# A change to a kernel

A Trainium2 kernel in Tile for eight cores. Each change is traced through the code before it is run; then its result is given, and at the end why.

## The inputs

From the reference program:

~~~python
kernel_name = 'mk_adj_preln_d1_adj_r2_3ef6f4'
~~~

The reference program's inputs, by name, type and shape, before any split over the cores:

~~~text
x: bfloat16 [2048, 512]
adj: bfloat16 [2048, 2048]
L0_gnn_W1: bfloat16 [512, 64]
L0_gnn_W2: bfloat16 [64, 64]
L0_gnn_W3: bfloat16 [512, 64]
L0_gnn_U1_0: bfloat16 [512, 512]
L0_gnn_U1_1: bfloat16 [512, 512]
L0_gnn_U2_0: bfloat16 [512, 512]
L0_gnn_U2_1: bfloat16 [512, 512]
L0_gnn_gamma: bfloat16 [512]
L0_gnn_beta: bfloat16 [512]
~~~

## The kernel

This version passes the check below.

~~~python
import math
from concourse import mybir
from concourse.libnrt import PhysicalAddress, get_dma_mask_from_physical, logical_to_physical_core_id
from concourse.masks import make_identity
F32 = mybir.dt.float32
BF16 = mybir.dt.bfloat16
ALU = mybir.AluOpType
ACTF = mybir.ActivationFunctionType
AX = mybir.AxisListType
N = 2048
D = 512
DA = 64
EPS = 1e-5
NIT = 10
NE = 7
ND = 1408
NC = 1536
FLOOR = 0.0999 / N
KW = 130
GROUPS = [list(range(8))]
def input_shard_spec():
    rows = (("core_a", "core_b", "hbm"), None)
    return {"x": rows, "adj": rows}
def kernel(tc, ins, outs):
    nc = tc.nc
    x, adj, out = ins["x"], ins["adj"], outs[0]
    V, S, G, T = nc.vector, nc.scalar, nc.gpsimd, nc.tensor
    SYNC = mybir.DependencyInfo(mybir.DependencyClass.Sync, mybir.DependencyReason.DATA)
    E = mybir.EngineType
    with (
        tc.sbuf_pool(name="const", bufs=1) as cp,
        tc.sbuf_pool(name="work", bufs=2) as wp,
        tc.sbuf_pool(name="tiny", bufs=4) as tp,
        tc.psum_pool(name="psL", bufs=3) as psL,
        tc.psum_pool(name="psT", bufs=2) as psT,
        tc.manual_schedule(engines={E.PE, E.DVE, E.Activation, E.Pool}),
    ):
        def acc_tile(shape):
            return psL.tile(shape, F32, name="pl")
        def tr_tile(shape, dt=BF16):
            return psT.tile(shape, dt, name="pt")
        S.preload_act_table_set("natural_log_exp_and_others")
        warm_src = cp.tile([128, 512], BF16, name="warm_src")
        V.memset(warm_src[:], 0.0)
        x_sb = cp.tile([128, 2, D], BF16, name="x_sb")
        for t in range(2):
            nc.sync.dma_start(out=x_sb[:, t, :], in_=x[t * 128 : (t + 1) * 128, :])
        W1 = cp.tile([128, 4, DA], BF16, name="W1")
        WKQ = cp.tile([128, 4, 2 * DA], BF16, name="WKQ")
        W2 = cp.tile([DA, DA], BF16, name="W2")
        nc.sync.dma_start(out=WKQ[:, :, :DA], in_=ins["L0_gnn_W3"][:, :].rearrange("(k p) m -> p k m", p=128))
        nc.sync.dma_start(out=W1[:], in_=ins["L0_gnn_W1"][:, :].rearrange("(k p) m -> p k m", p=128))
        nc.sync.dma_start(out=W2[:], in_=ins["L0_gnn_W2"][:, :])
        adj_sb = cp.tile([128, 2, N], BF16, name="adj_sb")
        for t in range(2):
            nc.sync.dma_start(out=adj_sb[:, t, :], in_=adj[t * 128 : (t + 1) * 128, :])
        gam = cp.tile([128, D], BF16, name="gam")
        bet = cp.tile([128, D], BF16, name="bet")
        ident = cp.tile([128, 128], BF16, name="ident")
        make_identity(nc, ident[:])
        eps_t = cp.tile([128, 1], F32, name="eps_t")
        G.memset(eps_t[:], EPS)
        ones = cp.tile([128, 128], BF16, name="ones")
        G.memset(ones[:], 1.0)
        oF = [[cp.tile([128, m, D], BF16, name="oF%d%d" % (t, m)) for m in (3, 4)] for t in range(2)]
        for o in oF[0] + oF[1]:
            G.memset(o[:], 0.0)
        def warm(src, count, wid=512):
            if count < 1:
                return
            pt = acc_tile([128, 512])
            for _ in range(count):
                T.matmul(pt[:, :wid], lhsT=src[:, :128], rhs=src[:, :wid], start=True, stop=True)
        def copy(eng, dst, src):
            if eng == "v":
                V.tensor_copy(out=dst, in_=src)
            else:
                S.activation(out=dst, in_=src, func=ACTF.Copy)
        def gather(dst, src, pat):
            with tc.collective(replica_groups=GROUPS, shared_outs=[dst], sems=1) as cc:
                (recv,) = cc.sems
                inc = cc.remote_dma_broadcast_einops(dst, src, remote_sem=recv, repeat=pat)
                cc.wait_inc(recv, inc, acquire=[dst])
        def rstd_of(mv, tag):
            rstd = wp.tile([128, 1], F32, name="rstd_" + tag)
            S.activation(out=rstd[:], in_=mv[:, 1:2], func=ACTF.Ln, bias=eps_t[:], scale=1.0)
            S.activation(out=rstd[:], in_=rstd[:], func=ACTF.Exp, scale=-0.5)
            return rstd
        warm(warm_src, 9)
        h = cp.tile([128, 2, D], BF16, name="h")
        hT = cp.tile([128, 4, 256], BF16, name="hT")
        w1t = cp.tile([DA, 4, 128], BF16, name="w1t")
        def bn(src, tag):
            st = wp.tile([128, 6], F32, name="st_" + tag)
            V.bn_stats(out=st[:], in_=src)
            return st
        def aggr(st, tag):
            mv = wp.tile([128, 2], F32, name="mv_" + tag)
            V.bn_aggr(out=mv[:], in_=st[:])
            return mv
        mv0 = aggr(bn(x_sb[:, 0, :], "a"), "a")
        mv1 = aggr(bn(x_sb[:, 1, :], "a"), "a")
        rstd0 = rstd_of(mv0, "a")
        rstd1 = rstd_of(mv1, "a")
        hn = wp.tile([128, D], BF16, name="hn")
        V.tensor_scalar(out=hn[:], in0=x_sb[:, 0, :], scalar1=mv0[:, 0:1], scalar2=rstd0[:], op0=ALU.subtract, op1=ALU.mult)
        nmr = wp.tile([128, 1], F32, name="nmr")
        V.tensor_scalar(out=nmr[:], in0=mv1[:, 0:1], scalar1=rstd1[:], scalar2=-1.0, op0=ALU.mult, op1=ALU.mult)
        V.tensor_scalar(out=h[:, 0, :], in0=hn[:], scalar1=0.0, scalar2=None, op0=ALU.max)
        S.activation(out=h[:, 1, :], in_=x_sb[:, 1, :], func=ACTF.Relu, scale=rstd1[:], bias=nmr[:])
        pw = tr_tile([DA, 4, 128])
        for k in range(4):
            T.transpose(pw[:, k, :], W1[:, k, :], ident[:])
        copy("v", w1t[:], pw[:])
        def transp(src2, dst, t):
            pt = tr_tile([128, 4, 128])
            for k in range(4):
                T.transpose(pt[:, k, :], src2[:, t, k * 128 : (k + 1) * 128], ident[:])
            return lambda eng: copy(eng, dst[:, :, t * 128 : (t + 1) * 128], pt[:])
        def proj(lo, eng):
            dst = cp.tile([DA, 256], BF16, name="pj%d" % lo)
            pk = acc_tile([DA, 256])
            for k in range(4):
                T.matmul(pk[:], lhsT=WKQ[:, k, lo : lo + DA], rhs=hT[:, k, :], start=(k == 0), stop=(k == 3))
            copy(eng, dst[:], pk[:])
            return dst
        adjT = cp.tile([128, 16, 256], BF16, name="adjT")
        def adj_block(t, b, eng):
            pt = tr_tile([128, 4, 128])
            for k in range(4):
                j = b * 4 + k
                T.transpose(pt[:, k, :], adj_sb[:, t, j * 128 : (j + 1) * 128], ident[:])
            copy(eng, adjT[:, b * 4 : b * 4 + 4, t * 128 : (t + 1) * 128], pt[:])
        warm(warm_src, 1)
        transp(h, hT, 0)("v")
        pw2 = acc_tile([128, 4, DA])
        for k in range(4):
            T.matmul(pw2[:, k, :], lhsT=w1t[:, k, :], rhs=W2[:], start=True, stop=True)
        copy("v", WKQ[:, :, DA:], pw2[:])
        transp(h, hT, 1)("s")
        kt = cp.tile([DA, 2, 128], BF16, name="kt")
        KT0 = [cp.tile([DA, 8, 128], BF16, name="KT0%d" % t) for t in range(2)]
        def key(t):
            pk = acc_tile([DA, 128])
            for k in range(4):
                T.matmul(pk[:], lhsT=WKQ[:, k, :DA], rhs=hT[:, k, t * 128 : (t + 1) * 128], start=(k == 0), stop=(k == 3))
            copy("v", kt[:, t, :], pk[:])
        hF = cp.tile([128, 16, D], BF16, name="hF")
        kqF = cp.tile([128, 16, KW], BF16, name="kqF")
        shared = [KT0[0][:], KT0[1][:], hF[:], kqF[:]]
        first_cc = tc.collective(replica_groups=GROUPS, shared_outs=shared, sems=4)
        cc = first_cc.__enter__()
        def share(i, src, pat):
            inc = cc.remote_dma_broadcast_einops(shared[i], src, remote_sem=cc.sems[i], repeat=pat)
            cc.wait_inc(cc.sems[i], inc, acquire=[shared[i]])
        key(0)
        share(0, kt[:, 0, :], "R p f -> S p R f")
        adj_block(0, 0, "s")
        key(1)
        share(1, kt[:, 1, :], "R p f -> S p R f")
        share(2, h[:], "R p t d -> S p (R t) d")
        adj_block(0, 1, "s")
        qt = proj(DA, "v")
        adj_block(0, 2, "v")
        adj_block(0, 3, "s")
        kq = cp.tile([128, 2, KW], BF16, name="kq")
        G.memset(kq[:], 1.0)
        lnf = cp.tile([128, 2], F32, name="lnf")
        G.memset(lnf[:, 0:1], 0.5 * math.log(FLOOR))
        G.memset(lnf[:, 1:2], math.log(FLOOR))
        tab = cp.tile([128, 2, NIT + 1], F32, name="tab")
        for n in range(NIT):
            G.memset(tab[:, 0, n : n + 1], 0.5 ** (n + 1))
            G.memset(tab[:, 1, n : n + 1], -(0.5 ** (n + 1)))
        G.memset(tab[:, 0, NIT : NIT + 1], 0.5 ** NIT)
        G.memset(tab[:, 1, NIT : NIT + 1], 0.0)
        def rows_kq(t, e):
            pk = tr_tile([128, 128], F32)
            for k in range(4):
                T.matmul(pk[:], lhsT=hT[:, k, t * 128 : (t + 1) * 128], rhs=WKQ[:, k, :], start=(k == 0), stop=(k == 3))
            copy(e, kq[:, t, :128], pk[:])
        def half_logits(qt, t, rhs):
            pl = acc_tile([128, 1024])
            for b in range(2):
                T.matmul(pl[:, b * 512 : (b + 1) * 512], lhsT=qt[:, t * 128 : (t + 1) * 128], rhs=rhs(b), start=True, stop=True)
            return pl
        class Row:
            def __init__(self, key, whole=False):
                self.whole = whole
                self.P = cp.tile([128, N], BF16, name="P" + key[1])
                self.mx = wp.tile([128, 2], F32, name="mx")
                self.f = wp.tile([128, 1], F32, name="f")
                self.nm = [None, None]
                self.ss = wp.tile([128, 2], F32, name="ss")
                self.stot = wp.tile([128, 1], F32, name="stot")
                self.w = wp.tile([128, 1], F32, name="w")
                self.fac = wp.tile([128, 2, NIT + 1], F32, name="fac")
                self.df = wp.tile([128, NIT + 1], F32, name="df")
                self.th = wp.tile([128, 1], F32, name="th")
                self.lim = wp.tile([128, 1], F32, name="lim")
                self.half = [None, None]
            def max(self, c):
                r = V.reduce_max(out=self.mx[:, c : c + 1], in_=self.half[c][:], axis=AX.X)
                if self.whole and not c:
                    return r
                self.nm[c] = wp.tile([128, 1], F32, name="nm%d" % c)
                return V.tensor_scalar(out=self.nm[c][:], in0=self.mx[:, c : c + 1], scalar1=self.mx[:, 0:1], scalar2=-1.0, op0=ALU.max, op1=ALU.mult)
            def exp(self, c):
                if c and not self.whole:
                    S.activation(out=self.f[:], in_=self.mx[:, 0:1], func=ACTF.Exp, bias=self.nm[1][:], scale=1.0)
                S.activation(out=self.P[:, c * 1024 : (c + 1) * 1024], in_=self.half[c][:], func=ACTF.Exp,
                             bias=self.nm[1 if self.whole else c][:], scale=1.0, accum_out=self.ss[:, c : c + 1])
            def rescale(self):
                V.tensor_scalar(out=self.P[:, :1024], in0=self.P[:, :1024], scalar1=self.f[:], scalar2=None, op0=ALU.mult)
            def start(self):
                scale = 1.0 if self.whole else self.f[:]
                S.activation(out=self.w[:], in_=self.ss[:, 0:1], func=ACTF.Ln, scale=scale, bias=self.ss[:, 1:2])
                S.activation(out=self.th[:], in_=self.w[:], func=ACTF.Exp, scale=0.5, bias=lnf[:, 0:1])
            def factors(self):
                S.activation(out=self.w[:], in_=self.w[:], func=ACTF.Identity, scale=1.0, bias=lnf[:, 1:2])
                S.activation(out=self.fac[:], in_=tab[:], func=ACTF.Exp, scale=self.w[:])
            def limits(self):
                if self.whole:
                    G.tensor_tensor(out=self.stot[:], in0=self.ss[:, 0:1], in1=self.ss[:, 1:2], op=ALU.add)
                else:
                    G.tensor_scalar(out=self.stot[:], in0=self.ss[:, 0:1], scalar1=self.f[:], scalar2=self.ss[:, 1:2], op0=ALU.mult, op1=ALU.add)
                G.tensor_scalar(out=self.lim[:], in0=self.stot[:], scalar1=0.1, scalar2=None, op0=ALU.mult)
                G.tensor_tensor(out=self.df[:], in0=self.fac[:, 1, :], in1=self.fac[:, 0, :], op=ALU.subtract)
            def act(self, nd=ND):
                self.nd = nd
                self.rl = tp.tile([128, 1], F32, name="rl")
                self.sg = tp.tile([128, 1], F32, name="sg")
                ja = wp.tile([128, N - 1280], BF16, name="ja")
                jb = wp.tile([128, N - 1280], BF16, name="jb")
                S.activation(out=jb[:, : N - nd], in_=self.P[:, nd:], func=ACTF.Sign, bias=self.th[:], scale=-1.0, accum_out=self.sg[:])
                S.activation(out=ja[:, : N - nd], in_=self.P[:, nd:], func=ACTF.Relu, bias=self.th[:], scale=-1.0, accum_out=self.rl[:])
                u = tp.tile([128, 1], F32, name="u")
                G.tensor_scalar(out=u[:], in0=self.sg[:], scalar1=float(N - nd), scalar2=self.th[:], op0=ALU.add, op1=ALU.mult)
                self.u2 = tp.tile([128, 1], F32, name="u2")
                G.tensor_scalar(out=self.u2[:], in0=u[:], scalar1=-0.5, scalar2=self.lim[:], op0=ALU.mult, op1=ALU.add)
            def dve(self, cols):
                jv = wp.tile([128, N], BF16, name="jv")
                self.dr = tp.tile([128, 1], F32, name="dr")
                V.scalar_tensor_tensor(out=jv[:, :cols], in0=self.P[:, :cols], scalar=self.th[:], in1=self.P[:, :cols],
                                       op0=ALU.is_lt, op1=ALU.mult, accum_out=self.dr[:])
            def act_count(self, keep=False):
                self.sg = tp.tile([128, 1], F32, name="sg")
                self.room = tp.tile([128, 1], F32, name="room")
                self.jb = jb = cp.tile([128, 512], BF16, name="jw%d" % keep) if keep else wp.tile([128, N - 1280], BF16, name="jb")
                S.activation(out=jb[:, : N - NC], in_=self.P[:, NC:], func=ACTF.Sign, bias=self.th[:], scale=-1.0, accum_out=self.sg[:])
            def act_room(self):
                S.activation(out=self.room[:], in_=self.sg[:], func=ACTF.Identity, bias=self.goal[:], scale=-0.5)
            def dve_sum(self, op, dst):
                jv = wp.tile([128, N], BF16, name="jv")
                V.tensor_scalar(out=jv[:, :NC], in0=self.P[:, :NC], scalar1=self.th[:], scalar2=None, op0=op, op1=ALU.add, accum_out=dst[:])
            def turn(self, n):
                col = lambda name: tp.tile([128, 1], F32, name=name)
                c1, ld, m1 = col("c1"), col("ld"), col("m1")
                self.act(NC)
                self.dve_sum(ALU.is_lt, c1)
                V.tensor_scalar(out=ld[:], in0=c1[:], scalar1=-float(NC), scalar2=self.th[:], op0=ALU.add, op1=ALU.mult)
                self.dve_sum(ALU.min, m1)
                yield
                sg, room = self.sg, col("room")
                G.tensor_scalar(out=room[:], in0=self.rl[:], scalar1=ld[:], scalar2=self.u2[:], op0=ALU.subtract, op1=ALU.add)
                self.dr = m1
                self.upd(n, room)
                s, g, rt = col("s"), col("g"), col("rt")
                self.goal = col("goal")
                yield
                V.tensor_scalar(out=g[:], in0=sg[:], scalar1=0.5, scalar2=c1[:], op0=ALU.mult, op1=ALU.add)
                V.tensor_tensor(out=s[:], in0=room[:], in1=m1[:], op=ALU.subtract)
                yield
                V.reciprocal(out=rt[:], in_=self.th[:])
                V.tensor_scalar(out=self.goal[:], in0=s[:], scalar1=rt[:], scalar2=g[:], op0=ALU.mult, op1=ALU.add)
            def count(self):
                self.dr = tp.tile([128, 1], F32, name="dr")
                self.dve_sum(ALU.is_lt, self.dr)
            def slack(self):
                u3 = tp.tile([128, 1], F32, name="u3")
                G.tensor_tensor(out=u3[:], in0=self.u2[:], in1=self.rl[:], op=ALU.add)
                return u3
            def upd(self, n, room, eng=G):
                q = tp.tile([128, 1], F32, name="q")
                eng.tensor_scalar(out=q[:], in0=self.dr[:], scalar1=room[:], scalar2=self.df[:, n + 1 : n + 2], op0=ALU.is_le, op1=ALU.mult)
                eng.tensor_scalar(out=self.th[:], in0=q[:], scalar1=self.fac[:, 0, n + 1 : n + 2], scalar2=self.th[:], op0=ALU.add, op1=ALU.mult)
        class Filler:
            def __init__(self, gen):
                self.gen, self.pend, self.cols = gen(self), [], ND
            def later(self, d, fn, cols=ND):
                p = [d, fn, cols]
                self.pend.append(p)
                return p
            def done(self, p):
                while any(p is o for o in self.pend):
                    yield 1
            def slot(self):
                for p in self.pend:
                    p[0] -= 1
                due = [p for p in self.pend if p[0] <= 0]
                self.pend = [p for p in self.pend if p[0] > 0]
                self.cols = max([p[2] for p in due], key=lambda c: abs(c - ND), default=ND)
                for p in due:
                    p[1]()
                if self.gen is not None and next(self.gen, 0) == 0:
                    self.gen = None
            def flush(self):
                while self.gen is not None or self.pend:
                    self.slot()
        def step(r, n, fill=None, hot=False, acted=False):
            nd = fill.cols if fill is not None else ND
            if n < NE - 1:
                if not acted:
                    r.act(nd)
                r.dve(nd)
                r.upd(n, r.slack())
            elif n < NE:
                r.rest = r.turn(n)
                next(r.rest)
                next(r.rest)
            else:
                r.act_count(hot)
                if n == NE:
                    next(r.rest)
                    if r.whole:
                        next(r.rest, None)
                r.count()
                if n == NE and not r.whole:
                    next(r.rest, None)
                r.act_room()
                if r.whole or n < NIT - 1:
                    r.upd(n, r.room)
            if fill is not None:
                fill.slot()
                if hot:
                    warm(r.jb, hot)
        def search(rows, fill, level):
            a, b = rows
            a.dve(N)
            a.upd(0, a.lim, V)
            b.start()
            a.act(1728)
            b.factors()
            fill.cols = 1728
            step(a, 1, fill, acted=True)
            b.limits()
            fill.cols = 1536
            for n in range(NIT - 1):
                if n == NIT - 2:
                    level(True)
                step(b, n, fill)
                if n + 2 < NIT:
                    step(a, n + 2, fill, 9 if n + 4 == NIT else 0)
            fill.flush()
        def mm(po, AT, t, X, at, js, first=0, last=15):
            for j in js:
                T.matmul(po, lhsT=AT[:, j, t * 128 : (t + 1) * 128], rhs=X[:, at(j), :], start=(j == first), stop=(j == last))
        def halves(b, ca, cb, heat, first, own):
            ca.compare(0)
            ca.compare(1)
            ca.product(0)
            step(b, NIT - 1)
            ca.product(1)
            warm(warm_src, heat)
            cb.level()
            ca.compare(2)
            ca.compare(3)
            ca.product(2)
            ca.product(3)
            warm(warm_src, heat - 1)
            cb.spread()
            own()
            cb.compare(0)
            cb.compare(1)
            cb.product(0)
            first()
            cb.compare(2)
            cb.product(1)
            cb.compare(3)
            cb.product(2)
            cb.product(3)
        class Cut:
            def __init__(self, r, AT, t, po, X, sums=None):
                self.ms = {}
                self.r, self.AT, self.t, self.po, self.X, self.sums = r, AT, t, po, X, sums
            def level(self, decide=False):
                r = self.r
                self.pt = pt = tr_tile([128, 128], F32)
                dg = [wp.tile([128, 128], BF16, name="dg%d" % i) for i in range(1 + decide)]
                if decide:
                    two = [wp.tile([128, 128], BF16, name="two%d" % i) for i in range(2)]
                    V.tensor_scalar(out=two[0][:], in0=ident[:], scalar1=r.th[:], scalar2=None, op0=ALU.mult)
                    V.tensor_scalar(out=two[1][:], in0=ident[:], scalar1=r.th[:], scalar2=r.fac[:, 0, NIT : NIT + 1], op0=ALU.mult, op1=ALU.mult)
                    for i, op in enumerate((ALU.is_le, ALU.is_gt)):
                        V.scalar_tensor_tensor(out=dg[i][:], in0=r.dr[:].to_broadcast([128, 128]), scalar=r.room[:], in1=two[i][:], op0=op, op1=ALU.mult)
                else:
                    S.activation(out=dg[0][:], in_=ident[:], func=ACTF.Copy, scale=r.th[:])
                for i, d in enumerate(dg):
                    T.matmul(pt[:], lhsT=ones[:], rhs=d[:], start=(i == 0), stop=(i == decide))
                if decide:
                    warm(warm_src, 3)
            def spread(self, eng="s"):
                self.thb = wp.tile([128, 128], BF16, name="thb")
                copy(eng, self.thb[:], self.pt[:])
            def part(self, c):
                return self.AT[:, c * 4 : c * 4 + 4, self.t * 128 : (self.t + 1) * 128]
            def compare(self, c):
                self.ms[c] = wp.tile([128, 4, 128], BF16, name="m")
                V.tensor_tensor(out=self.ms[c][:], in0=self.part(c), in1=self.thb[:].unsqueeze(1).to_broadcast([128, 4, 128]), op=ALU.is_ge)
            def product(self, c):
                V.tensor_tensor(out=self.part(c), in0=self.ms[c][:], in1=self.part(c), op=ALU.mult)
                self.mul(c)
            def mul(self, c):
                mm(self.po, self.AT, self.t, self.X, at1, range(4 * c, 4 * c + 4))
                if self.sums is not None:
                    for j in range(4 * c, 4 * c + 4):
                        T.matmul(self.sums, lhsT=self.AT[:, j, self.t * 128 : (self.t + 1) * 128], rhs=ones[:, 0:1], start=(j == 0), stop=(j == 15))
        at0 = lambda j: j
        at1 = lambda j: (j % 8) * 2 + j // 8
        def prep(r, early=None):
            a, b = r
            a.exp(1)
            a.rescale()
            a.start()
            a.factors()
            a.limits()
            last = b.max(1)
            if early is not None:
                early()
            b.exp(0)
            b.exp(1)
            return last
        ra, rb = Row("00"), Row("01", True)
        k0 = lambda t: (lambda b: KT0[t][:, 4 * b : 4 * b + 4, :])
        ra.half[0] = half_logits(qt, 0, k0(0))
        adj_block(1, 0, "s")
        adj_block(1, 1, "s")
        ra.half[1] = half_logits(qt, 0, k0(1))
        rb.half[0] = half_logits(qt, 1, k0(0))
        adj_block(1, 2, "s")
        ra.max(0)
        ra.exp(0)
        rows_kq(0, "s")
        rows_kq(1, "s")
        share(3, kq[:], "R p t d -> S p (R t) d")
        first_cc.__exit__(None, None, None)
        ra.max(1)
        rb.max(0)
        rb.half[1] = half_logits(qt, 1, k0(1))
        def more():
            adj_block(1, 3, "s")
        first = prep((ra, rb), more)
        U = {}
        late = []
        for nm in ("U1_1", "U2_1", "U1_0", "U2_0"):
            U[nm] = cp.tile([128, 4, D], BF16, name=nm)
            late.append(nc.sync.dma_start(out=U[nm][:], in_=ins["L0_gnn_" + nm][:, :].rearrange("(k p) m -> p k m", p=128)))
        late.append(nc.sync.dma_start(out=gam[:], in_=ins["L0_gnn_gamma"][:].unsqueeze(0).to_broadcast([128, D])))
        late.append(nc.sync.dma_start(out=bet[:], in_=ins["L0_gnn_beta"][:].unsqueeze(0).to_broadcast([128, D])))
        for i in late:
            tc.add_manual_dep(i.ins, first.ins.name, SYNC, reason="keep the queues free for the key exchange")
        rs = cp.tile([128, 2], F32, name="rs")
        rsum = cp.tile([128, 2], F32, name="rsum")
        Xf1 = cp.tile([128, 2, D], BF16, name="Xf1")
        Xf1T = cp.tile([128, 4, 256], BF16, name="Xf1T")
        wv = cp.tile([128, 2, D], BF16, name="wv")
        wF = cp.tile([128, 16, D], BF16, name="wF")
        def scaled(dst, po, sc):
            return lambda: S.activation(out=dst, in_=po[:], func=ACTF.Copy, scale=sc)
        def adj_mm(Xown, Xfull, t, per):
            po = acc_tile([128, D])
            T.matmul(po[:], lhsT=ident[:], rhs=Xown[:, t, :], start=True, stop=False)
            for j in range(0, 16, per):
                mm(po[:], adjT, t, Xfull, at0, range(j, min(16, j + per)), first=-1)
                yield 1
            return po
        def proj_mm(po, XT, t, Wt, first=True, last=True):
            for k in range(4):
                T.matmul(po[:], lhsT=XT[:, k, t * 128 : (t + 1) * 128], rhs=Wt[:, k, :], start=(first and k == 0), stop=(last and k == 3))
        def fill0(f):
            pr = acc_tile([128, 2])
            for t in range(2):
                for j in range(16):
                    T.matmul(pr[:, t : t + 1], lhsT=adjT[:, j, t * 128 : (t + 1) * 128], rhs=ones[:, 0:1], start=(j == 0), stop=(j == 15))
            def norm():
                V.tensor_scalar(out=rsum[:], in0=pr[:], scalar1=1.0, scalar2=1e-12, op0=ALU.add, op1=ALU.max)
                V.reciprocal(out=rs[:], in_=rsum[:])
            f.later(2, norm)
            yield 1
            got = []
            for t in range(2):
                po = yield from adj_mm(h, hF, t, 8)
                got.append(f.later(2, lambda po=po, t=t: copy("s", Xf1[:, t, :], po[:]), 1536))
            turned = []
            for t in range(2):
                yield from f.done(got[t])
                e = transp(Xf1, Xf1T, t)
                turned.append(f.later(2, lambda e=e: e("v"), 1344))
                yield 1
            for t in range(2):
                yield from f.done(turned[t])
                po = acc_tile([128, D])
                proj_mm(po, Xf1T, t, U["U1_1"])
                sent = f.later(2, scaled(wv[:, t, :], po, rs[:, t : t + 1]), 1568)
                yield 1
            yield from f.done(sent)
            gather(wF[:], wv[:], "R p t d -> S p (R t) d")
        AT0 = cp.tile([128, 16, 256], BF16, name="AT")
        nc.sync.dma_start_transpose(out=AT0[:, :, 0:128], in_=ra.P[:])
        nc.sync.dma_start_transpose(out=AT0[:, :, 128:256], in_=rb.P[:])
        f0 = Filler(fill0)
        pk = [acc_tile([128, KW]), None]
        cut = [Cut(r, AT0, t, pk[t] and pk[t][:], kqF) for t, r in enumerate((ra, rb))]
        search((ra, rb), f0, cut[0].level)
        cut[0].spread()
        kt1 = cp.tile([DA, 2, 128], BF16, name="kt1")
        qt1 = cp.tile([DA, 256], BF16, name="qt1")
        KT1 = [cp.tile([DA, 8, 128], BF16, name="KT1%d" % t) for t in range(2)]
        rows0 = (ra, rb)
        ra, rb = Row("10"), Row("11", True)
        ri0 = [cp.tile([128, 1], F32, name="ri0%d" % t) for t in range(2)]
        kq1 = [cp.tile([128, 128], BF16, name="kq1%d" % t) for t in range(2)]
        xb = cp.tile([128, 2, D], F32, name="xb")
        def kq_cols(t, e):
            pt = tr_tile([DA, 2, 128])
            T.transpose(pt[:, 0, :], kq1[t][:, :DA], ident[:])
            T.transpose(pt[:, 1, :], kq1[t][:, DA:], ident[:])
            copy(e, kt1[:, t, :], pt[:, 0, :])
            copy("s", qt1[:, t * 128 : (t + 1) * 128], pt[:, 1, :])
            gather(KT1[t][:], kt1[:, t, :], "R p f -> S p R f")
        def scale_kq(t):
            V.reciprocal(out=ri0[t][:], in_=pk[t][:, 128:129])
            V.tensor_scalar(out=kq1[t][:], in0=pk[t][:, :128], scalar1=ri0[t][:], scalar2=None, op0=ALU.mult)
        k1 = lambda t: (lambda b: KT1[t][:, 4 * b : 4 * b + 4, :])
        px = [None, None]
        def second():
            pk[1] = acc_tile([128, KW])
            cut[1].po = pk[1][:]
        def exchange():
            scale_kq(0)
            kq_cols(0, "s")
        halves(rows0[1], cut[0], cut[1], 6, exchange, second)
        ra.half[0] = half_logits(qt1, 0, k1(0))
        scale_kq(1)
        ra.max(0)
        kq_cols(1, "s")
        ra.exp(0)
        up = [cp.tile([128, 1], F32, name="up%d" % t) for t in range(2)]
        di = [[cp.tile([128, 128], BF16, name="di%d%d" % (t, i)) for i in range(2)] for t in range(2)]
        for t in range(2):
            d = wp.tile([128, 128], F32, name="d")
            G.tensor_scalar(out=d[:], in0=ident[:], scalar1=rsum[:, t : t + 1], scalar2=None, op0=ALU.mult)
            G.tensor_copy(out=di[t][0][:], in_=d[:])
            G.tensor_tensor(out=di[t][1][:], in0=d[:], in1=di[t][0][:], op=ALU.subtract)
            G.tensor_tensor(out=up[t][:], in0=ri0[t][:], in1=rsum[:, t : t + 1], op=ALU.mult)
        for t in range(2):
            G.tensor_tensor(out=xb[:, t, :], in0=x_sb[:, t, :], in1=bet[:], op=ALU.add)
        rb.half[0] = half_logits(qt1, 1, k1(0))
        rb.max(0)
        px[0] = tr_tile([128, D], F32)
        mm(px[0][:], AT0, 0, hF, at1, range(0, 1))
        ra.half[1] = half_logits(qt1, 0, k1(1))
        ra.max(1)
        rb.half[1] = half_logits(qt1, 1, k1(1))
        mm(px[0][:], AT0, 0, hF, at1, range(1, 16))
        prep((ra, rb))
        px[1] = tr_tile([128, D], F32)
        mm(px[1][:], AT0, 1, hF, at1, range(16))
        base = cp.tile([128, 2, D], F32, name="base")
        vv = cp.tile([128, 2, D], BF16, name="vv")
        vF = cp.tile([128, 16, D], BF16, name="vF")
        Xa1 = cp.tile([128, 2, D], BF16, name="Xa1")
        Xa1T = cp.tile([128, 4, 256], BF16, name="Xa1T")
        def fill1(f):
            def own(po, t):
                for i in range(2):
                    T.matmul(po[:], lhsT=di[t][i][:], rhs=h[:, t, :], start=(i == 0), stop=False)
                proj_mm(po, Xf1T, t, U["U1_0"], first=False, last=False)
                proj_mm(po, Xa1T, t, U["U2_0"], first=False, last=False)
                T.matmul(po[:], lhsT=ident[:], rhs=wv[:, t, :], start=False, stop=False)
            turned = []
            for t in range(2):
                scaled(Xa1[:, t, :], px[t], up[t][:])()
                e = transp(Xa1, Xa1T, t)
                turned.append(f.later(1, lambda e=e: e("v"), 1344))
                yield 1
            for t in range(2):
                yield from f.done(turned[t])
                po = acc_tile([128, D])
                proj_mm(po, Xa1T, t, U["U2_1"])
                sent = f.later(2, scaled(vv[:, t, :], po, rs[:, t : t + 1]), 1568)
                yield 1
            for t in range(2):
                po = acc_tile([128, D])
                own(po, t)
                yield 1
                if t == 0:
                    yield from f.done(sent)
                    gather(vF[:], vv[:], "R p t d -> S p (R t) d")
                for j in range(0, 16, 8):
                    mm(po[:], adjT, t, wF, at0, range(j, j + 8), first=-1)
                    yield 1
                f.later(2, scaled(base[:, t, :], po, rs[:, t : t + 1]), 1568)
        AT1 = cp.tile([128, 16, 256], BF16, name="AT")
        nc.sync.dma_start_transpose(out=AT1[:, :, 0:128], in_=ra.P[:])
        nc.sync.dma_start_transpose(out=AT1[:, :, 128:256], in_=rb.P[:])
        f1 = Filler(fill1)
        cut = [Cut(r, AT1, t, None, vF) for t, r in enumerate((ra, rb))]
        search((ra, rb), f1, cut[0].level)
        cut[0].spread()
        def to_root(cc, t, src):
            for arm in tc.SwitchCoreId([E.Pool], n=128):
                rank = arm.logical % 8
                phys = [logical_to_physical_core_id(arm.logical - rank + r, arm.node_id_4) for r in range(8)]
                mask = [get_dma_mask_from_physical(phys[r], phys[0]) for r in range(8)]
                if rank:
                    root = PhysicalAddress.from_phys(phys[0], node_id=arm.node_id_4)
                    cc.remote_dma(oF[t][rank > 3][:, (rank - 1) % 3 if rank < 4 else rank - 4, :], src[:], remote_sem=cc.sems[2 * t + (rank > 3)], pid=root.pnc, routing_id=root.rid, dma_engine_mask=mask[rank])
                else:
                    cc.wait_entry_barrier(synchronizes=[o[:] for o in oF[t]])
                    for g in range(2):
                        sl = slice(1, 4) if g == 0 else slice(4, 8)
                        cc.wait_inc(cc.sems[2 * t + g], sum(bin(m).count("1") for m in mask[sl]), acquire=[oF[t][g][:]])
        both = [acc_tile([128, 2, D]) for t in range(2)]
        po = [p[:, 0, :] for p in both]
        sums = [p[:, 1, 0:1] for p in both]
        ri1 = [cp.tile([128, 1], F32, name="ri1%d" % t) for t in range(2)]
        for t in range(2):
            cut[t].po, cut[t].sums = po[t], sums[t]
        halves(rb, cut[0], cut[1], 0, lambda: None, lambda: None)
        with tc.collective(replica_groups=GROUPS, shared_outs=[o[:] for p in oF for o in p], sems=4) as cc:
            for t in range(2):
                y = wp.tile([128, D], F32, name="y")
                V.reciprocal(out=ri1[t][:], in_=sums[t])
                V.scalar_tensor_tensor(out=y[:], in0=po[t], scalar=ri1[t][:], in1=base[:, t, :], op0=ALU.mult, op1=ALU.add)
                mv = aggr(bn(y[:], "b"), "b")
                rstd = rstd_of(mv, "b")
                V.scalar_tensor_tensor(out=y[:], in0=y[:], scalar=mv[:, 0:1], in1=gam[:], op0=ALU.subtract, op1=ALU.mult)
                o_sb = cp.tile([128, D], BF16, name="o%d" % t)
                V.scalar_tensor_tensor(out=o_sb[:], in0=y[:], scalar=rstd[:], in1=xb[:, t, :], op0=ALU.mult, op1=ALU.add)
                to_root(cc, t, o_sb)
                rows = out[:, :].rearrange("(r t p) d -> p t r d", t=2, p=128)[:, t]
                nc.scalar.dma_start(out=rows[:, 0], in_=o_sb[:])
                nc.sync.dma_start(out=rows[:, 1:4], in_=oF[t][0][:])
                nc.sync.dma_start(out=rows[:, 4:], in_=oF[t][1][:])
~~~

## The check

Each version is built for the chip and then run in the instruction-level simulator with its race detector on. The run must end, and the outputs must be finite and agree with the reference within bounds. A version can fail by a data race, a semaphore race, a deadlock, NaN or inf, wrong values, a read of memory that it has not written, or a refusal by the build. The simulator fills memory that was never written with NaN and refuses most reads of bytes that still belong to an earlier tile. Tile gives a tile its slot at its first write; tiles of one tag take their slots in the order in which the code first writes them, while other ready work may be reordered; a deadlock over slots is found when the kernel is built.

## Change 1, to the kernel above

~~~diff
--- before.py
+++ after.py
@@ -185,8 +185,8 @@
                 T.matmul(pl[:, b * 512 : (b + 1) * 512], lhsT=qt[:, t * 128 : (t + 1) * 128], rhs=rhs(b), start=True, stop=True)
             return pl
         class Row:
-            def __init__(self, key, whole=False):
-                self.whole = whole
+            def __init__(self, key):
+                self.lead = key[1] == "0"
                 self.P = cp.tile([128, N], BF16, name="P" + key[1])
                 self.mx = wp.tile([128, 2], F32, name="mx")
                 self.f = wp.tile([128, 1], F32, name="f")
@@ -201,29 +201,23 @@
                 self.half = [None, None]
             def max(self, c):
                 r = V.reduce_max(out=self.mx[:, c : c + 1], in_=self.half[c][:], axis=AX.X)
-                if self.whole and not c:
-                    return r
                 self.nm[c] = wp.tile([128, 1], F32, name="nm%d" % c)
                 return V.tensor_scalar(out=self.nm[c][:], in0=self.mx[:, c : c + 1], scalar1=self.mx[:, 0:1], scalar2=-1.0, op0=ALU.max, op1=ALU.mult)
             def exp(self, c):
-                if c and not self.whole:
-                    S.activation(out=self.f[:], in_=self.mx[:, 0:1], func=ACTF.Exp, bias=self.nm[1][:], scale=1.0)
                 S.activation(out=self.P[:, c * 1024 : (c + 1) * 1024], in_=self.half[c][:], func=ACTF.Exp,
-                             bias=self.nm[1 if self.whole else c][:], scale=1.0, accum_out=self.ss[:, c : c + 1])
+                             bias=self.nm[c][:], scale=1.0, accum_out=self.ss[:, c : c + 1])
+            def factor(self):
+                S.activation(out=self.f[:], in_=self.mx[:, 0:1], func=ACTF.Exp, bias=self.nm[1][:], scale=1.0)
             def rescale(self):
                 V.tensor_scalar(out=self.P[:, :1024], in0=self.P[:, :1024], scalar1=self.f[:], scalar2=None, op0=ALU.mult)
             def start(self):
-                scale = 1.0 if self.whole else self.f[:]
-                S.activation(out=self.w[:], in_=self.ss[:, 0:1], func=ACTF.Ln, scale=scale, bias=self.ss[:, 1:2])
+                S.activation(out=self.w[:], in_=self.ss[:, 0:1], func=ACTF.Ln, scale=self.f[:], bias=self.ss[:, 1:2])
                 S.activation(out=self.th[:], in_=self.w[:], func=ACTF.Exp, scale=0.5, bias=lnf[:, 0:1])
             def factors(self):
                 S.activation(out=self.w[:], in_=self.w[:], func=ACTF.Identity, scale=1.0, bias=lnf[:, 1:2])
                 S.activation(out=self.fac[:], in_=tab[:], func=ACTF.Exp, scale=self.w[:])
             def limits(self):
-                if self.whole:
-                    G.tensor_tensor(out=self.stot[:], in0=self.ss[:, 0:1], in1=self.ss[:, 1:2], op=ALU.add)
-                else:
-                    G.tensor_scalar(out=self.stot[:], in0=self.ss[:, 0:1], scalar1=self.f[:], scalar2=self.ss[:, 1:2], op0=ALU.mult, op1=ALU.add)
+                G.tensor_scalar(out=self.stot[:], in0=self.ss[:, 0:1], scalar1=self.f[:], scalar2=self.ss[:, 1:2], op0=ALU.mult, op1=ALU.add)
                 G.tensor_scalar(out=self.lim[:], in0=self.stot[:], scalar1=0.1, scalar2=None, op0=ALU.mult)
                 G.tensor_tensor(out=self.df[:], in0=self.fac[:, 1, :], in1=self.fac[:, 0, :], op=ALU.subtract)
             def act(self, nd=ND):
@@ -322,13 +316,11 @@
                 r.act_count(hot)
                 if n == NE:
                     next(r.rest)
-                    if r.whole:
-                        next(r.rest, None)
                 r.count()
-                if n == NE and not r.whole:
+                if n == NE:
                     next(r.rest, None)
                 r.act_room()
-                if r.whole or n < NIT - 1:
+                if not r.lead or n < NIT - 1:
                     r.upd(n, r.room)
             if fill is not None:
                 fill.slot()
@@ -337,33 +329,31 @@
         def search(rows, fill, level):
             a, b = rows
             a.dve(N)
-            a.upd(0, a.lim, V)
+            a.upd(0, a.lim)
             b.start()
-            a.act(1728)
+            a.factors()
+            a.limits()
             b.factors()
-            fill.cols = 1728
-            step(a, 1, fill, acted=True)
             b.limits()
-            fill.cols = 1536
-            for n in range(NIT - 1):
-                if n == NIT - 2:
+            fill.cols = ND
+            step(b, 0, fill)
+            for n in range(1, NIT):
+                step(a, n, fill, 9 if n == NIT - 2 else 0)
+                if n == NIT - 1:
                     level(True)
                 step(b, n, fill)
-                if n + 2 < NIT:
-                    step(a, n + 2, fill, 9 if n + 4 == NIT else 0)
             fill.flush()
         def mm(po, AT, t, X, at, js, first=0, last=15):
             for j in js:
                 T.matmul(po, lhsT=AT[:, j, t * 128 : (t + 1) * 128], rhs=X[:, at(j), :], start=(j == first), stop=(j == last))
-        def halves(b, ca, cb, heat, first, own):
+        def halves(ca, cb, heat, first, own):
             ca.compare(0)
             ca.compare(1)
             ca.product(0)
-            step(b, NIT - 1)
+            ca.compare(2)
             ca.product(1)
             warm(warm_src, heat)
             cb.level()
-            ca.compare(2)
             ca.compare(3)
             ca.product(2)
             ca.product(3)
@@ -419,18 +409,22 @@
         at1 = lambda j: (j % 8) * 2 + j // 8
         def prep(r, early=None):
             a, b = r
+            if early is None:
+                b.exp(0)
+            a.factor()
             a.exp(1)
+            last = b.max(1)
             a.rescale()
+            if early is not None:
+                b.exp(0)
+            b.factor()
             a.start()
-            a.factors()
-            a.limits()
-            last = b.max(1)
+            b.rescale()
             if early is not None:
                 early()
-            b.exp(0)
             b.exp(1)
             return last
-        ra, rb = Row("00"), Row("01", True)
+        ra, rb = Row("00"), Row("01")
         k0 = lambda t: (lambda b: KT0[t][:, 4 * b : 4 * b + 4, :])
         ra.half[0] = half_logits(qt, 0, k0(0))
         adj_block(1, 0, "s")
@@ -517,7 +511,7 @@
         qt1 = cp.tile([DA, 256], BF16, name="qt1")
         KT1 = [cp.tile([DA, 8, 128], BF16, name="KT1%d" % t) for t in range(2)]
         rows0 = (ra, rb)
-        ra, rb = Row("10"), Row("11", True)
+        ra, rb = Row("10"), Row("11")
         ri0 = [cp.tile([128, 1], F32, name="ri0%d" % t) for t in range(2)]
         kq1 = [cp.tile([128, 128], BF16, name="kq1%d" % t) for t in range(2)]
         xb = cp.tile([128, 2, D], F32, name="xb")
@@ -539,7 +533,7 @@
         def exchange():
             scale_kq(0)
             kq_cols(0, "s")
-        halves(rows0[1], cut[0], cut[1], 6, exchange, second)
+        halves(cut[0], cut[1], 6, exchange, second)
         ra.half[0] = half_logits(qt1, 0, k1(0))
         scale_kq(1)
         ra.max(0)
@@ -627,7 +621,7 @@
         ri1 = [cp.tile([128, 1], F32, name="ri1%d" % t) for t in range(2)]
         for t in range(2):
             cut[t].po, cut[t].sums = po[t], sums[t]
-        halves(rb, cut[0], cut[1], 0, lambda: None, lambda: None)
+        halves(cut[0], cut[1], 0, lambda: None, lambda: None)
         with tc.collective(replica_groups=GROUPS, shared_outs=[o[:] for p in oF for o in p], sems=4) as cc:
             for t in range(2):
                 y = wp.tile([128, D], F32, name="y")
~~~

### Trace

**1. The diff, hunk by hunk.**
- `Row.__init__`: `whole` is replaced by `self.lead`. The tiles and tags (`mx`, `f`, `ss`, `stot`, `w`, `fac`, `df`, `th`, `lim`, in `wp`, bufs=2) are as before.
- `max`, `exp`, new `factor`: both rows now write `nm0`, `nm1` and `f`.
- `start`, `limits`: both always use `f`.
- `step`: the second row takes the order next / count / next; the last `upd` is skipped for the lead row only.
- `search`: `a.upd(0, a.lim)` moves from Vector to Pool; `a.factors()` and `a.limits()` appear here; the loop is reordered and both rows finish inside it.
- `halves`: `step(b, NIT - 1)` and its argument leave; `ca.compare(2)` moves up (`wp` tag `m`).
- `prep`: `a.factors()` and `a.limits()` leave; `factor` and `b.rescale()` enter.
- The calls to `Row` and `halves` lose arguments.

**2. Second row's maxima.** Is `nm[0]` there for `b.exp(0)`? `rb.max(0)` now goes on past the reduce and writes `nm[0] = max(mx0, mx0) * -1 = -mx0`. It is called before `prep` in both layers. `b.max(1)` then gives `nm[1] = -max(mx1, mx0)`. The tag `nm0` has two slots and now four tiles: 00, 01, 10, 11. Row 10's write needs row 00's slot, whose last reader is `ra.exp(0)` of the first layer, far earlier. Closed.

**3. `factor` and `rescale`.** `f = exp(mx0 + nm1)`, which is exp(m0 - max). In `prep`, `a.factor()` follows `ra.max(1)`, called before `prep`. `b.factor()` follows `last = b.max(1)`. `b.rescale()` follows `b.exp(0)` and `b.factor()` in code order, and Tile adds the waits between ACT and DVE. `b.exp(1)` writes columns 1024 to 2047, disjoint from the rescaled ones. `b.start()` forms Ln(ss0·f + ss1) after all of these. `f` has two slots and rows 00, 01, 10, 11 use it in turn. Each scalar operand taken from a tile is [128, 1] fp32 in SBUF. Closed.

**4. PSUM slots around `prep`.** `pl` has three slots of two banks. Layer 0 fills them with ra.half0, ra.half1 and rb.half0; rb.half1 waits for ra.half0, which `ra.exp(0)`, earlier on ACT, releases. The added `f` activation reads only SBUF. `early()` is still `adj_block(1, 3, "s")` on a `pt` slot. In layer 1 ra.half0 is released by `ra.exp(0)` before rb.half1, too. No cycle.

**5. `search`, first trip.** Which lines write what `a.upd(0, a.lim)` reads? Its body is:

`eng.tensor_scalar(out=q[:], in0=self.dr[:], scalar1=room[:], scalar2=self.df[:, n + 1 : n + 2], ...)`
`eng.tensor_scalar(out=self.th[:], in0=q[:], scalar1=self.fac[:, 0, n + 1 : n + 2], scalar2=self.th[:], ...)`

With n = 0 it reads `dr`, `lim`, `df[:, 1:2]`, `fac[:, 0, 1:2]` and `th`.
- `dr`: written by `a.dve(N)`, the line before.
- `th`: written by `a.start()`, which `prep` still calls.
- `lim`: written only by `limits()`.
- `df`: written only by `limits()`.
- `fac`: written only by `factors()`.

The new `prep` runs `a.factor()`, `a.exp(1)`, `b.max(1)`, `a.rescale()`, `b.exp(0)`, `b.factor()`, `a.start()`, `b.rescale()`, `early()`, `b.exp(1)`. The names `factor` and `factors` are different: `factor` writes `f`, not `fac`. Neither `factors` nor `limits` remains in `prep`.

Between `prep` and `search` in layer 0 stand the `U` loads, `gam`, `bet`, tile declarations, two DMA transposes, `Filler` and `Cut`. None calls them.

The new `search` begins:

`a.dve(N)`, `a.upd(0, a.lim)`, `b.start()`, `a.factors()`, `a.limits()`.

So `a.lim`, `a.df` and `a.fac` are read two to three calls before their first write.

**6. Could the order be repaired by scheduling?** Pool and Activation are both in `tc.manual_schedule(engines={E.PE, E.DVE, E.Activation, E.Pool})`. `upd` and `limits` are both on Pool, `upd` first in the code. Tile's dependencies follow access history: a read with no earlier write has no producer, and the later write becomes a write after the read. Nothing can carry `limits()` back ahead of `upd`.

Could an earlier row have left values? Tile objects are new for each `Row`; row 00 is the first user of the `lim`, `df` and `fac` tags. These bytes were never written under those names, and at the read the tile has no first write and hence no slot. The finding holds from layer 0, on every schedule. How the builder words it, or whether it lets the read through to NaN bytes, the printed lines do not show.

**7. Is `upd` on Pool legal otherwise?** `eng=G` is the default, and other `upd` calls use SBUF tiles only. PSUM is closed to GpSimd, by the Trainium skill's PSUM page, but no operand here is in PSUM. Legal.

**8. The rest of `search`.** `b.factors()` and `b.limits()` precede `step(b, 0, fill)`, so the second row is sound. For n = 1, `step(a, 1)` comes after `a.limits()`. At n = 6 `turn` runs to its second yield. At n = 7 the third `next` reads the old `sg` held locally, and the fourth makes `goal` before `act_room`. `sg` tiles in order are a6, b6, a7, b7; a8 takes the slot of a6, last read at a7. With four slots this closes. At n = 8 row a is hot, giving `jw9` of 512 columns, the width `warm` reads.

At n = 9 row a skips `upd`, and `level(True)` decides from `dr` and `room`. Row b runs its own `upd`, so `cb.level()` has a final `th`. There are 1 + 18 = 19 filler slots against 18 formerly, with 18 passed before `level` against 17. The filler's transposes come no later relative to it.

**9. `halves`.** `m` has two slots: compare 0, compare 1, product 0, then compare 2 takes slot 0 after its reader; product 1 frees slot 1 for compare 3. All are on Vector in that order. Closed. Both `halves` calls match the new signature.

**10. Forecast.** The softmax split, slots and loop order trace clean. The one fault is `a.upd(0, a.lim)` ahead of `a.factors()` and `a.limits()`: certain, and met in the first layer. Reading `lim`, `df` and `fac` before any write is the failure expected; NaN in `q` and `th`, or a build that stops over the slotless tile, are weaker alternatives.

Verdict before the run: it reads memory that it has not written, or goes out of bounds (chance of passing: 3 in 100).

### Result

The version read memory that it had not written, or went out of bounds.

~~~text
concourse.bass_interp.WorkerFailure: Worker process crashed during simulation: 1 (exit code 1), 2 (exit code 1), 3 (exit code 1), 4 (exit code 1), 5 (exit code 1), 6 (exit code 1), 7 (exit code 1), 8 (exit code 1)
Worker 1 raised RuntimeError: Attempt to read data for sbuf tensor lim_299 (id: 51) accessed memory that's uninitialized
(The other workers' errors are in this exception's `raised`, and on stderr.)
~~~

## Trying a fix

Step 5 of the trace found this fault. The message's sbuf tensor lim_299 is row 00's `lim`, which `a.upd(0, a.lim)` reads before `a.limits()` writes it. The repair must put that `upd` after both `a.factors()` and `a.limits()`; both layers share `search`.

~~~diff
--- before.py
+++ after.py
@@ -330,8 +330,8 @@
             a, b = rows
             a.dve(N)
-            a.upd(0, a.lim)
             b.start()
             a.factors()
             a.limits()
+            a.upd(0, a.lim)
             b.factors()
             b.limits()
~~~

`fac`, `lim` and `df` are now written before the Pool `upd` reads them, and `dr` and `th` already were. Neither `factors` nor `limits` reads the updated `th`, so the values are right. `step(a, 1, ...)` still follows the update. No tile is added. The risk is a slot cycle or value fault in the reordered loop that the crash hid; counts of `pl`, `pt`, `sg`, `room` and `m` close, so a pass is likely. Chance of passing: 88 in 100.

The patched version passed the check.

The run confirms that `search` ends without a refused read and with values within bounds once `a.upd(0, a.lim)` follows `a.limits()`; the patched version was not run on a chip. The patch cures the fault. The update needs `fac`, `lim` and `df` anyway, so no needed overlap is lost, and it stays on Pool as the change wanted. The printed code shows no other place to mend.

## Why change 1 failed

The rule comes from the message and the code: a tile must be written before it is read. In the passing kernel `prep` called `a.factors()` and `a.limits()` before `search`, which protected the first update.

A chip would compare `dr` with leftover bytes and scale `th` by a leftover factor, so the search would start from an arbitrary threshold (not run).

The trace in hindsight. The forecast was right, and step 5 decided it by looking for the writers of each operand; step 6 closed the escape through scheduling.

The filler counts of step 8 hold on a recount. The old search passed `fill` to `step(a, 1, ...)`, nine steps of b and eight of a, 18 in all, with 1 + 16 = 17 before `level(True)`: one, then two for each n from 0 to 7. The new search has 1 + 18 = 19, with 1 + 16 + 1 = 18 before `level(True)`. The pass of the patched version agrees with the slot and order arguments of steps 8 and 9.

The result settles the doubt over wording: the build let the read through, and the simulator refused it.

To carry over. When set-up calls move out of one helper and into another, list every operand of the first consumer and find its writer earlier in program order; a similar name such as `factor` beside `factors` does not supply it.
